# A change to a kernel

A Trainium2 kernel in raw Bass for eight cores. Each change is traced through the code before it is run; then its result is given, and at the end why.

## The inputs

From the reference program:

~~~python
kernel_name = 'mk_sandwich_d1_jaxref_1024_4cd6b0'
def setup_inputs(seed: int = 0):
    np.random.seed(seed)
    _w = jnp.asarray
    def _L0_attn_setup():
        import jax, jax.numpy as jnp
        import numpy as np
        B, N, QD = (4, 4096, 1024)
        HEADS, DIM_HEAD = (8, 64)
        HID = HEADS * DIM_HEAD
        SCALE = DIM_HEAD ** (-0.5)
        key = jax.random.key(seed)
        ks = jax.random.split(key, 6)
        s_in = 1.0 / np.sqrt(QD)
        s_h = 1.0 / np.sqrt(HID)
        return {'x': jax.random.normal(ks[0], (B, N, QD), dtype=jnp.float32), 'Wq': jax.random.uniform(ks[1], (QD, HID), jnp.float32, -s_in, s_in), 'Wk': jax.random.uniform(ks[2], (QD, HID), jnp.float32, -s_in, s_in), 'Wv': jax.random.uniform(ks[3], (QD, HID), jnp.float32, -s_in, s_in), 'Wo': jax.random.uniform(ks[4], (HID, QD), jnp.float32, -s_h, s_h), 'bo': jax.random.uniform(ks[5], (QD,), jnp.float32, -s_h, s_h)}
    _L0_attn_in = _L0_attn_setup()
    def _L0_ffn_setup():
        import jax, jax.numpy as jnp
        import numpy as np
        TOP_K = 2
        key = jax.random.key(seed)
        ks = jax.random.split(key, 8)
        B, S, D = (2, 2048, 1024)
        N_r, N_s = (16, 2)
        u = jax.random.normal(ks[0], (B, S, D), dtype=jnp.float32)
        centroids = jax.random.normal(ks[1], (N_r, D), dtype=jnp.float32)
        expert_biases = jnp.zeros((N_r,), dtype=jnp.float32)
        Wr = jax.random.normal(ks[2], (N_r, D, D), dtype=jnp.float32) * (1.0 / np.sqrt(D))
        br = jax.random.normal(ks[3], (N_r, D), dtype=jnp.float32) * 0.01
        Ws = jax.random.normal(ks[4], (N_s, D, D), dtype=jnp.float32) * (1.0 / np.sqrt(D))
        bs = jax.random.normal(ks[5], (N_s, D), dtype=jnp.float32) * 0.01
        return {'u': u, 'centroids': centroids, 'expert_biases': expert_biases, 'Wr': Wr, 'br': br, 'Ws': Ws, 'bs': bs}
    _L0_ffn_in = _L0_ffn_setup()
    _d = {
        "L0_attn_x": _L0_attn_in["x"],
        "L0_attn_Wq": _L0_attn_in["Wq"],
        "L0_attn_Wk": _L0_attn_in["Wk"],
        "L0_attn_Wv": _L0_attn_in["Wv"],
        "L0_attn_Wo": _L0_attn_in["Wo"],
        "L0_attn_bo": _L0_attn_in["bo"],
        "L0_ffn_centroids": _L0_ffn_in["centroids"],
        "L0_ffn_expert_biases": _L0_ffn_in["expert_biases"],
        "L0_ffn_Wr": _L0_ffn_in["Wr"],
        "L0_ffn_br": _L0_ffn_in["br"],
        "L0_ffn_Ws": _L0_ffn_in["Ws"],
        "L0_ffn_bs": _L0_ffn_in["bs"],
    }
    _x0 = _d["L0_attn_x"]
    _d["L0_attn_x"] = jax.random.normal(jax.random.fold_in(jax.random.key(seed), 1), (8, 4096, 1024), dtype=_x0.dtype)
    del _x0
    return _d
~~~

## The kernel

This version passes the check below. Parts that the changes do not touch are left out, as marked.

~~~python
from contextlib import contextmanager
import numpy as np
import ml_dtypes
import concourse.bass as bass
import concourse.mybir as mybir
from concourse.bass_utils import run_bass_kernel_spmd
F32 = mybir.dt.float32
BF16 = mybir.dt.bfloat16
U32 = mybir.dt.uint32
I32 = mybir.dt.int32
AF = mybir.ActivationFunctionType
ALU = mybir.AluOpType
AX = mybir.AxisListType
N_CORES = 8
NTOK = 4096
D = 1024
P = 128
NT = NTOK // P
NG = NT // 4
HEADS = 8
DH = 64
HID = 512
SCALE = DH ** -0.5
NE = 16
NSH = 2
EPS = 1e-5
# ... lines 27 to 33 stand in the diff
        self.lists = {k: [] for k in "PVAGS"}
        self.count = {}
        self.token = {}
# ... lines 37 to 39 left out
    def put(self, eng, key, fn, chan=None, n=1):
        chan, step = (chan, 16 * n) if chan else (eng, 1)
        self.count[chan] = self.count.get(chan, 0) + step
        assert key not in self.token, key
        self.token[key] = (chan, self.count[chan])
        self.lists[eng].append((fn, chan, step))
    def wait(self, e, *key):
        chan, value = self.token[key]
        mark = (self.now, chan)
        if self.seen.get(mark, 0) < value:
            self.seen[mark] = value
            e.wait_ge(self.sem[chan], value)
# ... lines 52 to 64 left out
    for reg, (c, _) in zip(regs, cols):
# ... lines 66 to 75 left out
def build_nc():
# ... lines 77 to 84 left out
    bo = ext("bo", [P, D])
    cen = ext("cen", [P, 8 * NE])
    ebi = ext("ebi", [P, NE])
    wr = ext("wr", [NE, P, WSZ])
    ws = ext("ws", [NSH, P, WSZ])
    brr = ext("brr", [NE, D])
    bss = ext("bss", [NSH, D])
# ... lines 92 to 98 left out
    wbf = internal("wbf", [NE + 1, P, WSZ], BF16)
    ud = internal("ud", [NTOK, D], BF16)
    lst = internal("lst", [NBLK * P, 2], BF16)
    yr = internal("yr", [2 * NTOK, D], F32)
    gtd = internal("gtd", [NE + NSH, NTOK], BF16)
    size = 212736
    base, _ = nc.bump_sbuf(size, "left", align_bytes=128)
    AT = nc.alloc_sbuf_tensor_at
    def at(name, shape, dt, off):
        return AT(name, shape, dt, offset=base + off)
    XH = 0
    WB = 131072
    V8 = WB + 3 * 16384
    CN = V8 + 8192
    xh = [at(f"xh{t}", [P, D], F32, XH + t * 4096) for t in range(NT)]
    cur = [CN]
    def const(name, shape, dt):
        n = int(np.prod(shape[1:])) * (2 if dt == BF16 else 4)
        t = at(name, shape, dt, cur[0])
        cur[0] += (n + 31) // 32 * 32
        return t
    sq = const("sq", [P, 4 * P], BF16)
    eye = sq[:, 0:P]
    upper = sq[:, P:2 * P]
    ones = sq[:, 2 * P:3 * P]
    rows3 = sq[:, 3 * P:4 * P]
    ct = const("ct", [P, 8 * NE], BF16)
    ebr = const("ebr", [P, NE], F32)
    cst = const("cst", [P, 80], F32)
    iota16 = cst[:, 0:16]
    ebase = cst[:, 16:32]
# ... lines 130 to 136 left out
    gate = const("gate", [P, 2 * NT], F32)
    cA = const("cA", [P, NT], F32)
    nm2 = const("nm2", [P, NT], F32)
    rs2 = const("rs2", [P, NT], F32)
# ... lines 141 to 152 left out
    ssb = const("ssb", [P, 4], F32)
# ... lines 154 to 159 stand in the diff
    mx = const("mx", [P, 32], F32)
# ... lines 161 to 165 left out
    Mc = const("Mc", [P, 80], BF16)
    M4 = const("M4", [P, 64], BF16)
# ... lines 168 to 173 left out
    TM = (cur[0] + 127) // 128 * 128
    assert TM + 17408 <= size, TM
    OV = RES * 4096
# ... lines 177 to 186 left out
    Mb = at("Mb", [P, 4 * D], BF16, V8)
    qs = [at(f"qs{i}", [P, HID], F32, TM + i * 2048) for i in range(2)]
    qe = [at(f"qe{i}", [P, HID], F32, TM + 4096 + i * 2048) for i in range(2)]
    qn = [at(f"qn{i}", [P, HID], BF16, TM + 8192 + i * 1024) for i in range(2)]
    Esb = at("Esb", [P, 512], F32, TM + 10240)
# ... lines 192 to 198 stand in the diff
    uT = [at(f"uT{i}", [P, D], BF16, TM + i * 2048) for i in range(2)]
    wsa = at("wsa", [P, D], F32, TM + 4096)
    wsb = at("wsb", [P, D], F32, TM + 8192)
    wsc = at("wsc", [P, D], BF16, TM + 12288)
    gts = at("gts", [NE, 512], BF16, TM + 16384)
# ... lines 204 to 219 stand in the diff
    pa = [PA(f"pa{i}", [P, 1024], F32) for i in range(2)]
    pm = [pa[0][:, 0:512], pa[0][:, 512:1024], pa[1][:, 0:512], pa[1][:, 512:1024]]
    pT = [PA(f"pT{i}", [P, 1024], BF16) for i in range(2)]
    pkf = PA("pkf", [P, 1024], F32)
    pK = [pkf[:, i * 512:(i + 1) * 512].bitcast(BF16) for i in range(2)]
    psr = pkf[:, 0:512]
    last_row = []
    Q = Queues()
    put, wait = Q.put, Q.wait
    class Ring:
# ... lines 230 to 236 left out
        def bank(self, key):
            return self.users[key][0]
# ... lines 239 to 242 left out
    rT = Ring(2)
# ... lines 244 to 253 stand in the diff
            e.memset(Mc[:], 0.0)
# ... lines 255 to 262 left out
    def X(t):
        def f(e):
            if t >= RES + 4:
                wait(e, "H", t - 4)
            if t >= 8:
                wait(e, "X", t - 8)
            return [e.dma_start(out=xt(t)[:], in_=xin[t * P:(t + 1) * P, :])]
        put("S", ("X", t), f, f"d_x{t % 8}")
# ... lines 271 to 296 left out
        def f(e):
            wait(e, "RS", g)
            if t >= 2:
                wait(e, "TH", t - 2)
            return e.tensor_scalar(hb[t % 2][:], xt(t)[:], ag[g % 2][:, 2 * i:2 * i + 1],
                                   rs[g % 2][:, i:i + 1], ALU.subtract, ALU.mult)
        put("V", ("H", t), f)
    def TH(t):
        key = ("TH", t)
# ... lines 306 to 318 left out
        def f(e):
            wait(e, "TH", t)
            if g >= 2:
                wait(e, "Q", 4 * (g - 2) + 3)
            o = hT[g % 2][:].rearrange("p (k n) -> p k n", k=8)[:, :, i * P:(i + 1) * P]
            return e.copy(o, pT[rT.bank(("TH", t))][:].rearrange("p (k n) -> p k n", k=8))
        put("A", ("EH", t), f)
    def K(g, c):
        key = ("K", g, c)
# ... lines 328 to 372 left out
        def f(e):
            wait(e, "TK", g, 3)
            if g >= 1:
                wait(e, "E", g - 1)
            return e.copy(ek[h][:], pK[h])
# ... lines 378 to 380 left out
        key = ("V", t)
# ... lines 382 to 393 left out
        def f(e):
            wait(e, "V", t)
            if t >= 4:
                wait(e, "E", t // 4 - 1)
            return e.copy(vb[t % 4][:], pm[rM.bank(("V", t))])
        put("A", ("EV", t), f)
    def E(g):
        key = ("E", g)
# ... lines 402 to 416 left out
        def f(e):
            wait(e, "DK", g)
            wait(e, "EU", g - 1)
            return e.activation(alk[:], dmk[:], AF.Exp)
# ... lines 421 to 439 left out
        key = ("Q", t)
# ... lines 441 to 465 left out
        def f(e):
            wait(e, "QS", t)
            if t >= 2:
                wait(e, "QN", t - 2)
            return e.activation(qe[t % 2][:], qs[t % 2][:], AF.Exp)
        put("A", ("QE", t), f)
    def QR(t):
        def f(e):
            wait(e, "QE", t)
            if t >= 2:
                wait(e, "QN", t - 2)
            e.tensor_reduce(qsm[t % 2][:].rearrange("p (h o) -> p h o", o=1), heads(qe[t % 2][:]), AX.X, ALU.add)
            e.drain()
            return e.reciprocal(rq[t % 2][:], qsm[t % 2][:])
        put("V", ("QR", t), f)
    def QN(t):
        def f(e):
            wait(e, "QR", t)
            if t >= 2:
                wait(e, "TQ", t - 2)
            return e.tensor_tensor(heads(qn[t % 2][:]), heads(qe[t % 2][:]), over(rq[t % 2][:]), ALU.mult)
        put("G", ("QN", t), f)
    def TQ(t):
        key = ("TQ", t)
        rT.take(key, ("EQ", t))
        def f(e):
            wait(e, "QN", t)
            rT.free(e, key)
            for c in range(4):
                m = e.transpose(pT[rT.bank(key)][:, c * P:(c + 1) * P], qn[t % 2][:, c * P:(c + 1) * P], eye)
            return m
        put("P", key, f)
    def EQ(t):
        def f(e):
# ... lines 500 to 515 stand in the diff
        for t in range(4):
# ... lines 517 to 535 stand in the diff
                QR(p[3])
# ... lines 537 to 539 left out
            KM(g, 0)
# ... lines 541 to 546 stand in the diff
            if n:
                ST(n[1])
            KM(g, 1)
# ... lines 550 to 561 stand in the diff
                ST(n[3])
# ... lines 563 to 567 left out
            if g:
# ... lines 569 to 596 stand in the diff
                TH(n[3])
# ... lines 598 to 619 stand in the diff
            EQ(t[1])
# ... lines 621 to 624 left out
        QR(t)
# ... lines 626 to 641 stand in the diff
            e.drain()
            for c in range(4):
                for h in range(2):
                    r = slice(h * DH, (h + 1) * DH)
                    k = slice(c * P + h * DH, c * P + (h + 1) * DH)
# ... lines 647 to 652 stand in the diff
            wait(e, "CX")
            rT.free(e, key)
            for c in range(4):
                m = e.transpose(pT[rT.bank(key)][:, c * P:(c + 1) * P], ctx[:, c * P:(c + 1) * P], eye)
# ... lines 657 to 662 stand in the diff
                rM.take(mk, ("ME", c, o))
# ... lines 664 to 669 left out
                put("P", mk, mm)
# ... lines 671 to 679 stand in the diff
            e.drain()
            e.tensor_tensor(bof[:], bof[:], bo3[:], ALU.subtract)
            e.drain()
            e.tensor_copy(bo3[32:64, :], bof[32:64, :])
            e.tensor_copy(bo3[64:96, :], bof[64:96, :])
            e.drain()
            e.tensor_tensor(bof[64:96, :], bof[64:96, :], bo3[64:96, :], ALU.subtract)
            e.drain()
            return e.tensor_copy(bo3[64:96, :], bof[64:96, :])
# ... lines 689 to 704 stand in the diff
                wait(e, "Y", t - 2)
# ... lines 706 to 713 left out
    def S1(t):
        def f(e):
            wait(e, "W", t)
            if t >= 2:
                wait(e, "R1", t - 2)
# ... lines 719 to 724 left out
    def R1(t):
        def f(e):
            wait(e, "S1", t)
            if t >= 2:
                wait(e, "Y", t - 2)
            e.activation(lv[t % 2][:, 0:1], ag[t % 2][:, 1:2], AF.Ln, bias=epsc[:])
            e.drain()
            return e.activation(rs[t % 2][:, 0:1], lv[t % 2][:, 0:1], AF.Exp, scale=-0.5)
        put("A", ("R1", t), f)
    def Y(t):
        def f(e):
# ... lines 736 to 739 left out
            e.scalar_tensor_tensor(xh[t][:], pa[t % 2][:], rs[t % 2][:, 0:1], xh[t][:], ALU.mult, ALU.add,
                                   accum_out=sml[t % 2][:, 0:1])
# ... lines 742 to 744 left out
    def SQ(t):
# ... lines 746 to 756 left out
    def U(t):
        def f(e):
            wait(e, "SQ", t)
            return e.tensor_scalar(ub[t % 8][:], xh[t][:], nm2[:, t:t + 1], rs2[:, t:t + 1], ALU.add, ALU.mult)
        put("V", ("U", t), f)
    def TU(t):
        key = ("TU", t)
        rT.take(key, ("EU2", t))
        def f(e):
            wait(e, "U", t)
            rT.free(e, key)
            for k in range(8):
                m = e.transpose(pT[rT.bank(key)][:, k * P:(k + 1) * P], ub[t % 8][:, k * P:(k + 1) * P], eye)
            return m
        put("P", key, f)
    def EU2(t):
        def f(e):
            wait(e, "TU", t)
            if t >= 2:
                wait(e, "SC", t - 2)
            return e.copy(uT[t % 2][:], pT[rT.bank(("TU", t))][:])
        put("A", ("EU2", t), f)
    def SC(t):
        b, i = divmod(t, 4)
        def f(e):
            wait(e, "EU2", t)
            if t == 0:
# ... lines 784 to 790 stand in the diff
            return m
        put("P", ("SC", t), f)
    def g4(ap):
        return ap.rearrange("p (i c) -> p i c", i=4)
    def bc(ap):
        return ap.rearrange("p (i o) -> p i o", o=1).to_broadcast([P, 4, 16])
    def bt(ap):
        return ap.rearrange("p (o c) -> p o c", o=1).to_broadcast([P, 4, 16])
    def RA(b):
        def f(e):
            wait(e, "SC", 4 * b + 3)
            if b == 0:
                wait(e, "ebr")
# ... lines 804 to 819 left out
        def f(e):
            wait(e, "RA", b)
            if b >= 1:
                wait(e, "RB", b - 1)
            return e.activation(e4[:], d4[:], AF.Exp)
        put("A", ("RX", b), f)
    def RB(b):
        def f(e):
# ... lines 828 to 842 left out
            e.drain()
# ... lines 844 to 847 left out
            e.drain()
            for i in range(4):
                m = e.tensor_tensor(Mc[:, 16 * (i + 1):16 * (i + 2)], Mc[:, 16 * i:16 * (i + 1)],
                                    M4[:, 16 * i:16 * (i + 1)], ALU.add)
                e.drain()
            e.tensor_tensor(g4(rt1[:]), g4(oh[0][:]), bc(gate[:, 8 * b:8 * b + 4]), ALU.mult)
            e.tensor_tensor(g4(rt2[:]), g4(oh[1][:]), bc(gate[:, 8 * b + 4:8 * b + 8]), ALU.mult)
            e.drain()
            return e.tensor_tensor(Gb[:], rt1[:], rt2[:], ALU.add)
        put("V", ("RB", b), f)
# ... lines 858 to 863 stand in the diff
    def TG(b):
        key = ("TG", b)
        rT.take(key, ("EG", b))
        def f(e):
            wait(e, "RB", b)
            rT.free(e, key)
            for i in range(4):
                m = e.transpose(pT[rT.bank(key)][0:NE, i * P:(i + 1) * P], Gb[:, i * 16:(i + 1) * 16], eye)
            return m
        put("P", key, f)
    def EG(b):
        def f(e):
            wait(e, "TG", b)
            if b >= 1:
                wait(e, "GD", b - 1)
            return e.copy(gts[:], pT[rT.bank(("TG", b))][0:NE, 0:512])
# ... lines 880 to 883 left out
        put("S", ("GD", b), g, "d_gd")
    def RC(b):
        def f(e):
            wait(e, "RK", b)
            e.tensor_tensor(g4(s4[:]), g4(psr[:, 64:128]), bt(ebase), ALU.add)
            e.drain()
            e.tensor_tensor(rt1[:], s4[:], oh[0][:], ALU.mult)
            e.tensor_tensor(rt2[:], s4[:], oh[1][:], ALU.mult)
            e.drain()
            e.tensor_reduce(posf[:, 0:4].rearrange("p (i o) -> p i o", o=1), g4(rt1[:]), AX.X, ALU.add)
            e.tensor_reduce(posf[:, 4:8].rearrange("p (i o) -> p i o", o=1), g4(rt2[:]), AX.X, ALU.add)
            e.drain()
            return e.tensor_copy(pos[:, 8 * b:8 * b + 8], posf[:])
        put("V", ("RC", b), f)
    def UO(t):
        def f(e):
            wait(e, "U", t)
            return [e.dma_start(out=ud[t * P:(t + 1) * P, :], in_=ub[t % 8][:])]
        put("S", ("UO", t), f, f"d_u{t % 8}")
    def SCAT(b):
        def f(e):
            wait(e, "RC", b)
# ... lines 906 to 911 left out
                bounds_check=last_row[0], oob_is_err=False) for k in range(2) for i in range(4)]
# ... lines 913 to 983 stand in the diff
        T = s4[:, 16:32]
        S = s4[:, 32:48]
        A = s4[:, 48:64]
        B = d4[:, 0:16]
        ohx = d4[:, 16:32]
# ... lines 989 to 1003 stand in the diff
            e.tensor_tensor(big.rearrange("p (a c) -> p a c", a=16),
# ... lines 1005 to 1054 left out
        key = ("TL",)
        rT.take(key, ("TX",))
        def tl(e):
            wait(e, "LI")
            rT.free(e, key)
            l2 = lt[:].rearrange("p (c d) -> p c d", d=2)
            for d in range(2):
# ... lines 1062 to 1067 stand in the diff
            dr = e.drain
# ... lines 1069 to 1076 left out
            return e.tensor_tensor(uidx[:], low[:], big[:, 0:80], ALU.add)
# ... lines 1078 to 1084 stand in the diff
                for t in range(NT - 8, NT):
                    wait(e, "UO", t)
# ... lines 1087 to 1100 stand in the diff
                return [e.dma_start(out=wfull[:, bass.ds(off, WSZ)],
                                    in_=wbf[bass.ds(exp, 1), :, :].rearrange("a p c -> (a p) c"), cond=new)]
        put("S", ("LD", j), f, f"d_ld{j % 4}")
    def XG(j):
        def f(e):
            if j == 0:
                wait(e, "TX")
# ... lines 1108 to 1120 stand in the diff
        def f(e):
# ... lines 1122 to 1128 stand in the diff
        def f(e):
            wait(e, "TX2", j)
            if j == 0:
                wait(e, "TX")
            if j >= 2:
                wait(e, "MM2", j - 2)
# ... lines 1135 to 1139 left out
    def MM2(j):
        def f(e, o):
            wait(e, "EX", j)
            if o == 0:
                if j < 3:
                    wait(e, "LD0", j)
# ... lines 1146 to 1153 left out
        def f0(e):
            f(e, 0)
            with from_table(nc, e, "PE", tabi, j, ((0, 2 * WSZ),)) as (off,):
                for o in range(2):
# ... lines 1158 to 1162 left out
                    if o == 0:
                        m.then_inc(Q.sem["P"], 1)
# ... lines 1165 to 1167 left out
        put("P", ("MM2", j), f0)
# ... lines 1169 to 1175 stand in the diff
                return e.copy(ro[j % 3][:, s], pa[j % 2][:, s])
            return e.tensor_copy(ro[j % 3][:, s], pa[j % 2][:, s])
        put("A" if o == 0 else "V", ("EO", j, o), f)
    def YS(j):
        def f(e):
            wait(e, "EO", j, 0)
            wait(e, "EO", j, 1)
            return [e.indirect_dma_start(
                out=yr[:], out_offset=bass.IndirectOffsetOnAxis(ap=yidx[:, j:j + 1], axis=0),
# ... lines 1185 to 1205 stand in the diff
            MM2(j)
            EO(j, 0)
            EO(j, 1)
# ... lines 1209 to 1214 stand in the diff
                wait(e, "YS", NSLOT - 1)
                wait(e, "YS", NSLOT - 2)
                wait(e, "YS", NSLOT - 3)
            if t >= 2:
                wait(e, "TS", t - 2)
            return e.tensor_scalar(ub2[t % 2][:], xh[t][:], nm2[:, t:t + 1], rs2[:, t:t + 1], ALU.add, ALU.mult)
        put("V", ("UR", t), f)
    def TS(t):
        key = ("TS", t)
        rT.take(key, ("ES", t))
        def f(e):
            wait(e, "UR", t)
            rT.free(e, key)
            for k in range(8):
                m = e.transpose(pT[rT.bank(key)][:, k * P:(k + 1) * P], ub2[t % 2][:, k * P:(k + 1) * P], eye)
            return m
        put("P", key, f)
# ... lines 1232 to 1247 stand in the diff
                wait(e, "BSX")
                wait(e, "EO", NSLOT - 1, 0)
                wait(e, "EO", NSLOT - 1, 1)
            if t >= 2:
                wait(e, "C1", t - 2)
            for o in range(2):
# ... lines 1254 to 1294 stand in the diff
        put("V", ("C3", t), h)
    def RF(t):
# ... lines 1297 to 1325 stand in the diff
        put("G", ("O", t), g)
        def h(e):
            wait(e, "O", t)
            return [e.dma_start(out=out[t * P:(t + 1) * P, :], in_=zo[t % 2][:])]
        put("S", ("OUT", t), h, f"d_o{t % 2}")
    def last_pass():
        def gtx_f(e):
            wait(e, "GD", NG - 1)
# ... lines 1334 to 1365 stand in the diff
            wait(e, "OUT", NT - 1)
            return e.drain()
# ... lines 1368 to 1370 left out
        def f(e):
            wait(e, "set")
            return e.memset(hv[:], 0.5)
# ... lines 1374 to 1386 left out
    for name in Q.count:
        Q.sem[name] = nc.alloc_semaphore("s_" + name)
    with nc.Block() as block:
        @block.sync
        def _(e):
            Q.emit("S", e)
        @block.gpsimd
        def _(e):
# ... lines 1395 to 1399 left out
        def _(e):
            Q.emit("P", e)
        @block.vector
        def _(e):
# ... lines 1404 to 1460 left out
~~~

## The check

Each version is built for the chip and then run in the instruction-level simulator with its race detector on. The run must end, and the outputs must be finite and agree with the reference within bounds. A version can fail by a data race, a semaphore race, a deadlock, NaN or inf, wrong values, a read of memory that it has not written, or a refusal by the build. The simulator fills memory that was never written with NaN and refuses most reads of bytes that still belong to an earlier tile.

## Change 1, to the kernel above

~~~diff
--- before.py
+++ after.py
@@ -27,7 +27,8 @@
 CAP = NTOK // P
 NBLK = (NE + 2) * CAP
 NSLOT = 2 * NTOK // P + NE - 1
-RES = 20
+RES = 16
+NCH = (NE - 3) * 8
 WSZ = 8 * D
 class Queues:
     def __init__(self):
@@ -154,6 +155,7 @@
     nqm = [const(f"nqm{i}", [P, 8], F32) for i in range(2)]
     qsm = [const(f"qsm{i}", [P, 8], F32) for i in range(2)]
     rq = [const(f"rq{i}", [P, 8], F32) for i in range(2)]
+    fb = [const(f"fb{i}", [P, 4], F32) for i in range(2)]
     sml = [const(f"sml{i}", [P, 16], F32) for i in range(2)]
     RO = cur[0]
     s4 = const("s4", [P, 64], F32)
@@ -192,7 +194,9 @@
     ctx = at("ctx", [P, 512], BF16, TM + 12288)
     ctxT = at("ctxT", [P, 512], BF16, TM + 13312)
     bo3 = at("bo3", [P, D], BF16, TM + 14336)
-    bof = at("bof", [P, D], F32, OV + 16384)
+    bof = at("bof", [P, D], F32, WB + 32768)
+    fst = [at(f"fst{i}", [P, D], F32, OV + 49152 + i * 4096) for i in range(3)]
+    bst = [at(f"bst{i}", [P, D], BF16, OV + 61440 + i * 2048) for i in range(2)]
     qT = [at(f"qT{t}", [P, HID], BF16, WB + (t * 1024 if t < 16 else 32768 + (t - 16) * 1024))
           for t in range(NT)]
     ub = [at(f"ub{i}", [P, D], BF16, WB + 16384 + i * 2048) for i in range(8)]
@@ -204,16 +208,15 @@
     uidx = at("uidx", [P, 80], U32, TM + 16384)
     yidx = at("yidx", [P, 80], U32, TM + 16704)
     wfull = at("wfull", [P, 3 * WSZ], BF16, WB)
-    xs = [at(f"xs{i}", [P, D], BF16, V8 + i * 2048) for i in range(3)]
+    xs = [at(f"xs{i}", [P, D], BF16, V8 + i * 2048) for i in range(4)]
     xsT = [at(f"xsT{i}", [P, D], BF16, TM + i * 2048) for i in range(2)]
     ro = [at(f"ro{i}", [P, D], F32, TM + 4096 + i * 4096) for i in range(3)]
-    r1 = [at(f"r1_{i}", [P, D], F32, WB + i * 4096) for i in range(3)]
-    r2 = [at(f"r2_{i}", [P, D], F32, WB + 32768 + i * 4096) for i in range(3)]
+    rr = [at(f"rr{i}", [P, D], F32, WB + (i * 4096 if i < 4 else 32768)) for i in range(5)]
+    zo = [at(f"zo{i}", [P, D], F32, WB + 36864 + i * 4096) for i in range(2)]
+    uT2 = [at(f"uT2_{i}", [P, D], BF16, WB + 45056 + i * 2048) for i in range(2)]
     gtx = at("gtx", [NE + NSH, NTOK], BF16, V8)
-    acc = [at(f"acc{i}", [P, D], F32, TM + i * 4096) for i in range(2)]
-    ub2 = [at(f"ub2_{i}", [P, D], BF16, TM + 8192 + i * 2048) for i in range(2)]
-    uT2 = [at(f"uT2_{i}", [P, D], BF16, TM + 12288 + i * 2048) for i in range(2)]
-    zo = [at(f"zo{i}", [P, D], F32, WB + (12288 if i == 0 else 45056)) for i in range(2)]
+    acc = [at(f"acc{i}", [P, D], F32, TM + i * 4096) for i in range(3)]
+    ub2 = [at(f"ub2_{i}", [P, D], BF16, TM + 12288 + i * 2048) for i in range(2)]
     brx = at("brx", [NE + NSH, D], BF16, RO)
     assert TM + 17408 <= size, (TM, size)
     PA = nc.alloc_psum_tensor
@@ -244,10 +247,15 @@
     rM = Ring(4)
     def setup():
         put("S", ("sq",), lambda e: [e.dma_start(out=sq[:], in_=sq_in[:])], "d_sq")
+        for t in range(4):
+            X(t)
         put("S", ("cst",), lambda e: [e.dma_start(out=cst[:], in_=cst_in[:])], "d_cst")
         put("S", ("ent",), lambda e: [e.dma_start(out=ent[:], in_=ent_in[:])], "d_ent")
+        put("S", ("ebr",), lambda e: [e.dma_start(out=ebr[:], in_=ebi[:])], "d_ebr")
+        for t in range(4, 8):
+            X(t)
+        put("S", ("bof",), lambda e: [e.dma_start(out=bof[:], in_=bo[:])], "d_bof")
         put("S", ("lst",), lambda e: [e.dma_start(out=lst[:], in_=blank[:])], "d_lst")
-        put("S", ("ebr",), lambda e: [e.dma_start(out=ebr[:], in_=ebi[:])], "d_ebr")
         def v0(e):
             e.memset(epsc[:], EPS)
             e.memset(ones16[:], 1.0)
@@ -500,16 +508,46 @@
             wait(e, "TQ", t)
             return e.copy(qT[t][:], pT[rT.bank(("TQ", t))][:, 0:512])
         put("A", ("EQ", t), f)
-    def prep(m):
-        def f(e):
-            if m >= 2:
-                wait(e, "V" if m < 12 else "W", (m - 2) // 2 * 4 + 3 if m < 12 else 4 * (m - 12) + 2)
-            return [e.dma_start(out=wbf[m].rearrange("p (a c) -> (p a) c", a=8),
-                                in_=wr[m].rearrange("p (a c) -> (p a) c", a=8))]
-        put("G", ("prep", m), f, f"d_p{m % 4}")
+    def chunk(n):
+        return wr[3 + n // 8][:, n % 8 * D:(n % 8 + 1) * D], wbf[3 + n // 8][:, n % 8 * D:(n % 8 + 1) * D]
+    def PL(n):
+        def f(e):
+            if n >= 3:
+                wait(e, "PX", n - 3)
+            return [e.dma_start(out=fst[n % 3][:], in_=chunk(n)[0])]
+        put("S", ("PL", n), f, f"d_pl{n % 3}")
+    def PX(n):
+        def f(e):
+            wait(e, "PL", n)
+            if n >= 2:
+                wait(e, "PS", n - 2)
+            if n % 2:
+                return e.tensor_copy(bst[n % 2][:], fst[n % 3][:])
+            return e.copy(bst[n % 2][:], fst[n % 3][:])
+        put("G" if n % 2 else "A", ("PX", n), f)
+    def PS(n):
+        def f(e):
+            wait(e, "PX", n)
+            return [e.dma_start(out=chunk(n)[1], in_=bst[n % 2][:])]
+        put("S", ("PS", n), f, f"d_ps{n % 2}")
+    todo = [0]
+    def prep():
+        n = todo[0]
+        todo[0] += 1
+        if n == 0:
+            PL(0)
+            PL(1)
+        if n + 2 < NCH:
+            PL(n + 2)
+        PX(n)
+        if n:
+            PS(n - 1)
+        if n == NCH - 1:
+            PS(n)
+    def X4(g, i):
+        if 4 * g + 8 + i < NT:
+            X(4 * g + 8 + i)
     def first_pass():
-        for t in range(16):
-            X(t)
         for t in range(4):
             ST(t)
         RS(0)
@@ -517,19 +555,11 @@
             H(t)
             TH(t)
             EH(t)
-        prep(0)
-        prep(1)
+        B3()
         for g in range(NG):
             n = [4 * g + 4 + i for i in range(4)] if g + 1 < NG else []
             p = [4 * g - 4 + i for i in range(4)] if g else []
             t = [4 * g + i for i in range(4)]
-            for i in range(4):
-                if 16 + 4 * g + i < NT:
-                    X(16 + 4 * g + i)
-            if g >= 1:
-                for m in range(2 + (g - 1) * 2, 2 + g * 2):
-                    if m < 12:
-                        prep(m)
             K(g, 0)
             if p:
                 TQ(p[2])
@@ -541,6 +571,7 @@
             if p:
                 EQ(p[2])
             KE(g, 0)
+            prep()
             K(g, 1)
             if p:
                 TQ(p[3])
@@ -550,12 +581,14 @@
             if p:
                 EQ(p[3])
             KE(g, 1)
+            prep()
             K(g, 2)
             TK(g, 0)
             if n:
                 ST(n[2])
             KM(g, 2)
             KE(g, 2)
+            prep()
             K(g, 3)
             TK(g, 1)
             if n:
@@ -569,28 +602,37 @@
                 AL(g)
             if n:
                 H(n[0])
+            X4(g, 0)
             EV(t[0])
+            prep()
             V(t[1])
             TK(g, 3)
             if n:
                 H(n[1])
                 TH(n[0])
+            X4(g, 1)
             EK(g, 0)
             EK(g, 1)
             if n:
                 EH(n[0])
             EV(t[1])
+            prep()
             V(t[2])
             if n:
                 TH(n[1])
                 H(n[2])
                 EH(n[1])
+            X4(g, 2)
+            if g == NG - 1:
+                WO()
             EV(t[2])
+            prep()
             V(t[3])
             if n:
                 TH(n[2])
                 H(n[3])
                 EH(n[2])
+            X4(g, 3)
             EV(t[3])
             QQ(t[0])
             if n:
@@ -598,22 +640,29 @@
                 EH(n[3])
             QS(t[0])
             QE(t[0])
+            prep()
             QQ(t[1])
             E(g)
             QS(t[1])
             QR(t[0])
             QN(t[0])
             QE(t[1])
+            prep()
             QQ(t[2])
             TQ(t[0])
             EU(g)
+            if g == NG - 1:
+                CX()
             QS(t[2])
             QR(t[1])
             QN(t[1])
             EQ(t[0])
             QE(t[2])
+            prep()
             QQ(t[3])
             TQ(t[1])
+            if g == NG - 1:
+                TC()
             QS(t[3])
             QR(t[2])
             QN(t[2])
@@ -626,16 +675,12 @@
         QN(t)
         TQ(t)
         EQ(t)
-    def middle():
-        def bof_f(e):
-            wait(e, "E", NG - 1)
-            wait(e, "Q", NT - 1)
-            return [e.dma_start(out=bof[:], in_=bo[:])]
-        put("S", ("bof",), bof_f, "d_bof")
+    def WO():
         def wo_f(e):
             wait(e, "K", NG - 1, 3)
             return [e.dma_start(out=wob[:], in_=wo[:])]
         put("G", ("wo",), wo_f, "d_wo")
+    def CX():
         def cx(e):
             e.drain()
             e.reciprocal(ssb[:], ssb[:])
@@ -647,6 +692,7 @@
                     m = e.tensor_scalar(ctx[r, k], Esb[r, k], ssb[r, c:c + 1], None, ALU.mult)
             return m
         put("V", ("CX",), cx)
+    def TC():
         key = ("TC",)
         rT.take(key, ("EC",))
         def tc(e):
@@ -657,6 +703,7 @@
             return m
         put("P", key, tc)
         put("V", ("EC",), lambda e: (wait(e, "TC"), e.tensor_copy(ctxT[:], pT[rT.bank(key)][:, 0:512]))[-1])
+    def middle():
         for c in range(4):
             for o in range(2):
                 mk = ("MM", c, o)
@@ -671,9 +718,12 @@
                 def me(e, c=c, o=o, mk=mk):
                     wait(e, *mk)
                     wait(e, "V", NT - 1)
-                    return e.tensor_scalar(Mb[:, c * D + o * 512:c * D + (o + 1) * 512], pm[rM.bank(mk)],
-                                           SCALE, None, ALU.mult)
-                put("V", ("ME", c, o), me)
+                    dst = Mb[:, c * D + o * 512:c * D + (o + 1) * 512]
+                    if o:
+                        return e.tensor_scalar(dst, pm[rM.bank(mk)], SCALE, None, ALU.mult)
+                    return e.activation(dst, pm[rM.bank(mk)], AF.Copy, scale=SCALE)
+                put("V" if o else "A", ("ME", c, o), me)
+    def B3():
         def b3(e):
             wait(e, "bof")
             e.tensor_copy(bo3[:], bof[:])
@@ -689,16 +739,17 @@
         put("V", ("B3",), b3)
     def X2(t):
         def f(e):
-            wait(e, "E", NG - 1)
-            wait(e, "B3")
-            if t >= RES + 4:
-                wait(e, "X2", t - 4)
+            wait(e, "Q", NT - 1)
+            if t >= RES + 12:
+                wait(e, "PS", NCH - 1)
+                wait(e, "PS", NCH - 2)
             return [e.dma_start(out=xh[t][:], in_=xin[t * P:(t + 1) * P, :])]
         put("S", ("X2", t), f, f"d_xx{t % 4}")
     def W(t):
         def f(e):
             wait(e, "EQ", t)
             if t == 0:
+                wait(e, "ME", 3, 0)
                 wait(e, "ME", 3, 1)
                 wait(e, "B3")
             if t >= 2:
@@ -784,7 +835,6 @@
                 wait(e, "ct")
             if b >= 1 and i == 0:
                 wait(e, "RA", b - 1)
-                wait(e, "RC", b - 1)
             for k in range(8):
                 m = e.matmul(psr[:, i * 16:(i + 1) * 16], uT[t % 2][:, k * P:(k + 1) * P],
                              ct[:, k * NE:(k + 1) * NE], start=(k == 0), stop=(k == 7))
@@ -858,6 +908,8 @@
     def RK(b):
         def f(e):
             wait(e, "RB", b)
+            if b >= 1:
+                wait(e, "RC", b - 1)
             e.matmul(psr[:, 64:128], upper, M4[:], start=True, stop=False)
             return e.matmul(psr[:, 64:128], ones, Mc[:, 0:64], start=False, stop=True)
         put("P", ("RK", b), f)
@@ -913,71 +965,87 @@
         put("G", ("SCAT", b), f, f"d_sc{b % 2}", 8)
     def WS(k):
         def la(e):
-            if k == 0:
+            if k >= 1:
+                wait(e, "WSD", k - 1)
+            else:
+                wait(e, "B3")
+                wait(e, "ME", 3, 0)
                 wait(e, "ME", 3, 1)
-                wait(e, "B3")
-            if k >= 1:
-                wait(e, "WSC", k - 1)
-            return [e.dma_start(out=wsa[:], in_=ws[0][:, k * D:(k + 1) * D])]
-        put("S", ("WSA", k), la, "d_wsa")
-        def lb(e):
-            return [e.dma_start(out=wsb[:], in_=ws[1][:, k * D:(k + 1) * D])]
-        put("S", ("WSB", k), lb, "d_wsb")
+            return [e.dma_start(out=o[:], in_=ws[i][:, k * D:(k + 1) * D]) for i, o in enumerate((wsa, wsb))]
+        put("S", ("WSA", k), la, "d_wsa", 2)
         def ad(e):
             wait(e, "WSA", k)
-            wait(e, "WSB", k)
-            return e.tensor_tensor(wsa[:], wsa[:], wsb[:], ALU.add)
-        put("G", ("WSD", k), ad)
-        def sc(e):
-            wait(e, "WSD", k)
             if k >= 1:
                 wait(e, "WSO", k - 1)
-            return e.tensor_scalar(wsc[:], wsa[:], 0.5, None, ALU.mult)
-        put("G", ("WSC", k), sc)
+            return e.tensor_tensor(wsc[:], wsa[:], wsb[:], ALU.add)
+        put("G", ("WSD", k), ad)
+    def WSO(k):
         def st(e):
-            wait(e, "WSC", k)
+            wait(e, "WSD", k)
             return [e.dma_start(out=wbf[NE][:, k * D:(k + 1) * D], in_=wsc[:])]
         put("S", ("WSO", k), st, "d_wso")
     def second_pass():
-        for t in range(RES, NT):
-            X2(t)
         W(0)
-        W(1)
-        S1(0)
-        R1(0)
-        for t in range(NT + 3):
-            if t + 1 < NT:
-                S1(t + 1)
-                R1(t + 1)
-            if t < NT:
-                Y(t)
-                SQ(t)
-            if t + 2 < NT:
-                W(t + 2)
-            if 1 <= t <= NT:
-                U(t - 1)
-                UO(t - 1)
-                TU(t - 1)
-                EU2(t - 1)
-            if 2 <= t <= NT + 1:
-                SC(t - 2)
-                if (t - 2) % 4 == 3:
-                    b = (t - 2) // 4
+        for s in range(NT + 6):
+            if 0 <= s - 3 < NT:
+                TU(s - 3)
+            if s + 1 < NT:
+                W(s + 1)
+            if 0 <= s - 3 < NT:
+                EU2(s - 3)
+            if s < NT:
+                S1(s)
+                R1(s)
+            if 0 <= s - 1 < NT:
+                Y(s - 1)
+                SQ(s - 1)
+            if 0 <= s - 2 < NT:
+                U(s - 2)
+                UO(s - 2)
+            if 0 <= s - 3 < NT:
+                SC(s - 3)
+            b, i = divmod(s - 7, 4)
+            if 0 <= b < NG:
+                if i == 0:
                     RA(b)
                     RX(b)
+                if i == 1:
                     RB(b)
                     RK(b)
                     TG(b)
                     EG(b)
+                if i == 2:
                     RC(b)
-                    if b < 8:
-                        WS(b)
-                    if b < 4:
-                        prep(12 + b)
                     SCAT(b)
+            if RES + s < RES + 12:
+                X2(RES + s)
+            for _ in range(2 if s % 2 else 1):
+                if todo[0] < NCH:
+                    prep()
+                    if todo[0] == NCH:
+                        for t in range(RES + 12, NT):
+                            X2(t)
+                        fill = [s]
+            if todo[0] == NCH and s > fill[0] and (s - fill[0]) % 2 == 1:
+                k = (s - fill[0]) // 2
+                if 1 <= k <= 8:
+                    WSO(k - 1)
+                if k < 8:
+                    WS(k)
+            if s == 20:
+                LD0(0)
+            if s == NT + 1:
+                LD0(2)
+        b = NG - 1
+        RC(b) if ("RC", b) not in Q.token else None
+        for k in range(8):
+            if ("WSA", k) not in Q.token:
+                WS(k)
+            if ("WSO", k) not in Q.token:
+                WSO(k)
     def tables():
         def cn(e):
-            wait(e, "RC", NG - 1)
+            wait(e, "RB", NG - 1)
             return e.matmul(psr[:, 128:144], ones, Mc[:, 64:80], start=True, stop=True)
         put("P", ("CN",), cn)
         n16 = s4[:, 0:16]
@@ -989,15 +1057,13 @@
         tmp = d4[:, 32:48]
         sc = [e4[:, i:i + 1] for i in range(24)]
         big = xsT[0][:].bitcast(F32)
-        lt = at("lt", [P, 2 * P], BF16, TM + 4096)
-        hi = at("hi", [P, 80], F32, TM + 4608)
-        low = at("low", [P, 80], F32, TM + 5120)
-        tf = at("tf", [P, 8], F32, TM + 5632)
+        lt = at("lt", [P, 2 * P], BF16, TM + 14336)
+        hi = at("hi", [P, 80], F32, TM + 14848)
+        low = at("low", [P, 80], F32, TM + 15168)
+        tf = at("tf", [P, 8], F32, TM + 15488)
         def tb(e):
             wait(e, "CN")
             wait(e, "SC", NT - 1)
-            wait(e, "WSC", 7)
-            wait(e, "WSO", 7)
             dr = e.drain
             e.tensor_copy(n16, psr[:, 128:144])
             dr()
@@ -1062,6 +1128,12 @@
                 m = e.transpose(pT[rT.bank(key)][:, d * 80:(d + 1) * 80], l2[0:80, :, d], eye[0:80, 0:80])
             return m
         put("P", key, tl)
+        def xz(e):
+            e.memset(xs[0][:], 0.0)
+            e.memset(xs[1][:], 0.0)
+            e.memset(xs[2][:], 0.0)
+            return e.memset(xs[3][:], 0.0)
+        put("V", ("XZ",), xz)
         def tx(e):
             wait(e, "TL")
             wait(e, "GD", NG - 1)
@@ -1078,7 +1150,6 @@
         put("V", ("TX",), tx)
     def LD0(n):
         def f(e):
-            wait(e, "prep", n)
             if n == 0:
                 wait(e, "W", 15)
             if n == 1:
@@ -1087,14 +1158,14 @@
                     wait(e, "TU", t)
             if n == 2:
                 wait(e, "W", NT - 1)
-            return [e.dma_start(out=wfull[:, n * WSZ:(n + 1) * WSZ], in_=wbf[n])]
-        put("S", ("LD0", n), f, f"d_l0{n}")
+            return [e.dma_start(out=wfull[:, n * WSZ:(n + 1) * WSZ], in_=wr[n])]
+        put("G", ("LD0", n), f, f"d_l0{n}")
     def LD(j):
         def f(e):
             if j == 1:
                 wait(e, "TB")
-                for m in range(12, NE):
-                    wait(e, "prep", m)
+                wait(e, "PS", NCH - 2)
+                wait(e, "PS", NCH - 1)
                 wait(e, "WSO", 7)
             wait(e, "MM2", j - 1)
             with from_table(nc, e, "SP", tabi, j, ((1, NE), (2, 2 * WSZ), (3, 1))) as (exp, off, new):
@@ -1108,13 +1179,13 @@
                 wait(e, "XZ")
                 for t in range(NT - 8, NT):
                     wait(e, "UO", t)
-            if j >= 3:
-                wait(e, "TX2", j - 3)
+            if j >= 4:
+                wait(e, "TX2", j - 4)
             return [e.indirect_dma_start(
-                out=xs[j % 3][:], out_offset=None, in_=ud[:],
+                out=xs[j % 4][:], out_offset=None, in_=ud[:],
                 in_offset=bass.IndirectOffsetOnAxis(ap=uidx[:, j:j + 1], axis=0),
                 bounds_check=last_row[2], oob_is_err=False)]
-        put("G", ("XG", j), f, f"d_xg{j % 3}")
+        put("G", ("XG", j), f, f"d_xg{j % 4}")
     def TX2(j):
         key = ("TX2", j)
         rT.take(key, ("EX", j))
@@ -1122,7 +1193,7 @@
             wait(e, "XG", j)
             rT.free(e, key)
             for k in range(8):
-                m = e.transpose(pT[rT.bank(key)][:, k * P:(k + 1) * P], xs[j % 3][:, k * P:(k + 1) * P], eye)
+                m = e.transpose(pT[rT.bank(key)][:, k * P:(k + 1) * P], xs[j % 4][:, k * P:(k + 1) * P], eye)
             return m
         put("P", key, f)
     def EX(j):
@@ -1169,7 +1240,10 @@
     def EO(j, o):
         def f(e):
             wait(e, "MM1" if o == 0 else "MM2", j)
-            if j >= 3:
+            if j < 3:
+                wait(e, "WSO", 7)
+                wait(e, "TX")
+            else:
                 wait(e, "YS", j - 3)
             s = slice(o * 512, (o + 1) * 512)
             if o == 0:
@@ -1185,21 +1259,15 @@
                 in_=ro[j % 3][:], in_offset=None, bounds_check=last_row[3], oob_is_err=False)]
         put("G", ("YS", j), f, f"d_ys{j % 3}")
     def experts():
-        for n in range(3):
-            LD0(n)
-        def xz(e):
-            wait(e, "W", NT - 1)
-            e.memset(xs[0][:], 0.0)
-            e.memset(xs[1][:], 0.0)
-            return e.memset(xs[2][:], 0.0)
-        put("V", ("XZ",), xz)
-        XG(0)
-        XG(1)
+        LD0(1)
+        for j in range(3):
+            XG(j)
+        BR()
         TX2(0)
         EX(0)
         for j in range(NSLOT):
-            if j + 2 < NSLOT:
-                XG(j + 2)
+            if j + 3 < NSLOT:
+                XG(j + 3)
             if j + 1 < NSLOT:
                 TX2(j + 1)
                 EX(j + 1)
@@ -1209,6 +1277,16 @@
             YS(j)
             if j + 1 < NSLOT:
                 LD(j + 1)
+    def BR():
+        def brx_f(e):
+            wait(e, "TX")
+            return [e.dma_start(out=brx[0:NE, :], in_=brr[:])]
+        put("G", ("BRX",), brx_f, "d_brx")
+        put("G", ("BSX",), lambda e: [e.dma_start(out=brx[NE:NE + NSH, :], in_=bss[:])], "d_bsx")
+    def slots_done(e):
+        for j in range(NSLOT - 4, NSLOT):
+            wait(e, "LD", j)
+        wait(e, "MM2", NSLOT - 1)
     def UR(t):
         def f(e):
             if t == 0:
@@ -1232,16 +1310,16 @@
     def ES(t):
         def f(e):
             wait(e, "TS", t)
+            if t == 0:
+                slots_done(e)
             if t >= 2:
                 wait(e, "SH", t - 2)
-            return e.copy(uT2[t % 2][:], pT[rT.bank(("TS", t))][:])
+            return e.activation(uT2[t % 2][:], pT[rT.bank(("TS", t))][:], AF.Copy, scale=0.5)
         put("A", ("ES", t), f)
     def SH(t):
         def f(e):
             wait(e, "ES", t)
             if t == 0:
-                for j in range(NSLOT - 3, NSLOT):
-                    wait(e, "LD", j)
                 wait(e, "GTX")
                 wait(e, "GTH")
                 wait(e, "BRX")
@@ -1254,41 +1332,42 @@
                 b = pa[t % 2][:, o * 512:(o + 1) * 512]
                 e.matmul(b, gtx[:, t * P:(t + 1) * P], brx[:, o * 512:(o + 1) * 512], start=True, stop=False)
                 for k in range(8):
-                    m = e.matmul(b, uT2[t % 2][:, k * P:(k + 1) * P], wfull[:, WSZ + k * D + o * 512:WSZ + k * D + (o + 1) * 512],
+                    m = e.matmul(b, uT2[t % 2][:, k * P:(k + 1) * P],
+                                 wfull[:, WSZ + k * D + o * 512:WSZ + k * D + (o + 1) * 512],
                                  start=False, stop=(k == 7))
             return m
         put("P", ("SH", t), f)
-    def RG(t):
-        b, i = divmod(t, 4)
-        def f(e):
-            if t == 0:
+    def RG(t, k):
+        n = 2 * t + k
+        def f(e):
+            if n == 0:
+                slots_done(e)
                 for j in range(NSLOT - 3, NSLOT):
                     wait(e, "YS", j)
-                    wait(e, "LD", j)
-                wait(e, "MM2", NSLOT - 1)
+            if n >= 5:
+                wait(e, "C2" if (n - 5) % 2 else "C1", (n - 5) // 2)
+            return [e.dma_start(out=rr[n % 5][:], in_=yr[k * NTOK + t * P:k * NTOK + (t + 1) * P, :])]
+        put("S", ("RG", t, k), f, f"d_rg{n % 5}")
+    def CC(t):
+        b, i = divmod(t, 4)
+        a = acc[t % 3]
+        def f(e):
+            wait(e, "SH", t)
+            wait(e, "RG", t, 0)
             if t >= 3:
-                wait(e, "C2", t - 3)
-            return [e.dma_start(out=o[t % 3][:], in_=yr[k * NTOK + t * P:k * NTOK + (t + 1) * P, :])
-                    for k, o in enumerate((r1, r2))]
-        put("S", ("RG", t), f, f"d_rg{t % 3}", 2)
-    def C1(t):
-        b, i = divmod(t, 4)
-        def f(e):
-            wait(e, "SH", t)
-            wait(e, "RG", t)
-            if t >= 2:
-                wait(e, "Z", t - 2)
-            return e.scalar_tensor_tensor(acc[t % 2][:], r1[t % 3][:], gate[:, 8 * b + i:8 * b + i + 1], pa[t % 2][:],
+                wait(e, "Z", t - 3)
+            return e.scalar_tensor_tensor(a[:], rr[2 * t % 5][:], gate[:, 8 * b + i:8 * b + i + 1], pa[t % 2][:],
                                           ALU.mult, ALU.add)
         put("V", ("C1", t), f)
         def g(e):
-            e.drain()
-            return e.scalar_tensor_tensor(acc[t % 2][:], r2[t % 3][:], gate[:, 8 * b + 4 + i:8 * b + 5 + i],
-                                          acc[t % 2][:], ALU.mult, ALU.add)
+            wait(e, "RG", t, 1)
+            wait(e, "C1", t)
+            return e.scalar_tensor_tensor(a[:], rr[(2 * t + 1) % 5][:], gate[:, 8 * b + 4 + i:8 * b + 5 + i],
+                                          a[:], ALU.mult, ALU.add)
         put("V", ("C2", t), g)
         def h(e):
-            e.drain()
-            e.scalar_tensor_tensor(acc[t % 2][:], xh[t][:], rs2[:, t:t + 1], acc[t % 2][:], ALU.mult, ALU.add,
+            wait(e, "C2", t)
+            e.scalar_tensor_tensor(a[:], xh[t][:], rs2[:, t:t + 1], a[:], ALU.mult, ALU.add,
                                    accum_out=sml[t % 2][:, 0:1])
             e.drain()
             return e.tensor_scalar(sml[t % 2][:, 1:2], sml[t % 2][:, 0:1], -1.0 / D, None, ALU.mult)
@@ -1297,29 +1376,29 @@
         def f(e):
             wait(e, "C3", t)
             s = sml[t % 2]
-            e.activation(pkf[:], acc[t % 2][:], AF.Square, bias=s[:, 1:2], accum_out=s[:, 2:3])
+            e.activation(pkf[:], acc[t % 3][:], AF.Square, bias=s[:, 1:2], accum_out=s[:, 2:3])
             e.drain()
             e.activation(s[:, 3:4], s[:, 2:3], AF.Ln, bias=epsc[:], scale=1.0 / D)
             e.drain()
             return e.activation(s[:, 4:5], s[:, 3:4], AF.Exp, scale=-0.5)
         put("A", ("RF", t), f)
+    def BF(t):
         def g(e):
             wait(e, "RF", t)
             s = sml[t % 2]
-            return e.tensor_scalar(s[:, 5:6], s[:, 1:2], s[:, 4:5], cA[:, t:t + 1], ALU.mult, ALU.subtract)
+            if t >= 2:
+                wait(e, "Z", t - 2)
+            return e.tensor_scalar(fb[t % 2][:, 0:1], s[:, 1:2], s[:, 4:5], cA[:, t:t + 1], ALU.mult, ALU.subtract)
         put("V", ("BF", t), g)
     def Z(t):
         def f(e):
             wait(e, "BF", t)
             if t >= 2:
                 wait(e, "OUT", t - 2)
-            if t == 0:
-                wait(e, "MM2", NSLOT - 1)
-                for j in range(NSLOT - 3, NSLOT):
-                    wait(e, "LD", j)
             s = sml[t % 2]
-            return e.activation(zo[t % 2][:], acc[t % 2][:], AF.Identity, bias=s[:, 5:6], scale=s[:, 4:5])
+            return e.activation(zo[t % 2][:], acc[t % 3][:], AF.Identity, bias=fb[t % 2][:, 0:1], scale=s[:, 4:5])
         put("A", ("Z", t), f)
+    def O(t):
         def g(e):
             wait(e, "Z", t)
             return e.tensor_tensor(zo[t % 2][:], zo[t % 2][:], xh[t][:], ALU.add)
@@ -1334,32 +1413,35 @@
             wait(e, "TX2", NSLOT - 1)
             return [e.dma_start(out=gtx[0:NE, :], in_=gtd[0:NE, :])]
         def gth(e):
-            wait(e, "TX2", NSLOT - 1)
             return [e.dma_start(out=gtx[NE:NE + NSH, :], in_=gtd[NE:NE + NSH, :])]
         put("S", ("GTX",), gtx_f, "d_gtx")
         put("S", ("GTH",), gth, "d_gth")
-        def brx_f(e):
-            for j in range(NSLOT - 3, NSLOT):
-                wait(e, "YS", j)
-            return [e.dma_start(out=brx[0:NE, :], in_=brr[:])]
-        put("G", ("BRX",), brx_f, "d_brx")
-        put("G", ("BSX",), lambda e: [e.dma_start(out=brx[NE:NE + NSH, :], in_=bss[:])], "d_bsx")
-        RG(0)
-        RG(1)
-        UR(0)
-        TS(0)
-        ES(0)
-        for t in range(NT):
-            if t + 2 < NT:
-                RG(t + 2)
-            if t + 1 < NT:
-                UR(t + 1)
-                TS(t + 1)
-                ES(t + 1)
-            SH(t)
-            C1(t)
-            RF(t)
-            Z(t)
+        for t in range(2):
+            RG(t, 0)
+            RG(t, 1)
+            UR(t)
+            TS(t)
+            ES(t)
+        SH(0)
+        UR(2)
+        for s in range(NT + 2):
+            if s + 2 < NT:
+                RG(s + 2, 0)
+                RG(s + 2, 1)
+                TS(s + 2)
+                ES(s + 2)
+            if s + 1 < NT:
+                SH(s + 1)
+            if s < NT:
+                CC(s)
+            if 0 <= s - 1 < NT:
+                RF(s - 1)
+                BF(s - 1)
+            if s + 3 < NT:
+                UR(s + 3)
+            if 0 <= s - 2 < NT:
+                Z(s - 2)
+                O(s - 2)
         def end(e):
             wait(e, "HD")
             wait(e, "OUT", NT - 2)
~~~

### Trace

1. Diff in order. RES 20 to 16 and NCH = 13*8 = 104. New `fb` consts. `bof` goes to WB+32768; `fst`/`bst` sit at OV+49152..OV+65536; `xs` has 4 buffers. `rr`, `zo`, `uT2`, `acc` and `ub2` are laid out anew. `setup` interleaves the `X` loads with `ebr` and `bof`. `prep` becomes PL/PX/PS in chunks on `d_pl`/`d_ps`. `B3`, `WO`, `CX` and `TC` move into `first_pass`. ME is split over A and V. X2 has new waits; its channel is `d_xx{t%4}`. SC loses its RC wait and RK gains one. WS drops its 0.5, which ES gains. `second_pass` is re-pipelined. CN waits RB. `lt/hi/low/tf` and XZ move. LD0 loads f32 `wr` on G. EO, GTX, BR, RG, CC, RF, BF, Z, O and `last_pass` are rescheduled.

2. Do `fst`/`bst` fit? OV = 16*4096 = 65536. `fst` spans 114688..126976 and `bst` 126976..131072, exactly xh[28..31]. X2(28) and later run `wait(e, "PS", NCH - 1)` and `wait(e, "PS", NCH - 2)`. PS(103) and PS(102) follow every PX, so the overlay is closed.

3. Prep count. `first_pass` calls `prep()` 9 times per g, so 72. `second_pass` does 1 on even s and 2 on odd s: 30 by s=19, the 31st at s=20, the 32nd at s=21. `fill = [21]`. WS(k) comes at s = 22+2k, so WS(7) is at s=36. WSO(7) is left to the tail loop. All tokens exist and none is put twice.

4. Prep ring. PL(n) waits PX(n-3), which waited PL(n-3), so `d_pl{n%3}` has one DMA in flight. PS(n) waits PX(n), which waited PS(n-2), so `d_ps{n%2}` is also ordered. PX(0) finds PL(0) and PL(1) queued ahead. No cycle appears: X(20) on S waits H(16), already put on V, and PX on A waits only for earlier S entries.

5. `bof` against qT[16..19]. Both use WB+32768..36864. EQ(16) follows TQ(16), QN(16) and QR(16), and QR(16) comes after B3 in V's queue; its V count includes B3's increment. No conflict. `bo3` at TM+14336 is apart from qs, qe, qn, Esb, ctx and ctxT.

6. Does X2 overwrite live first-pass data? It now has only `wait(e, "Q", NT - 1)`; the old B3 wait also covered ME. X2(16+s) is put at step s after UO(s-2). From s=2 on, S has blocked on U(0), which follows W(0) and its waits for ME(3,0) and ME(3,1). Only X2(16) and X2(17), at OV..OV+8192, lack that cover. The lines placing `wob` and the `xt` slots are left out, so nothing is charged here.

7. The semaphore of X2. The channel is `f"d_xx{t % 4}"`, so X2(16), X2(20), X2(24) and X2(28) all add 16 to `d_xx0`, with tokens 16, 32, 48 and 64. The old code had `if t >= RES + 4: wait(e, "X2", t - 4)`. The new code keeps only the Q wait, and from t=28 the two PS waits. Is X2(20) ordered behind X2(16)'s completion some other way? On S, X2(16) is issued at s=0 and X2(20) at s=4. Between them stand UO(0..2), which wait U(0..2), and PL/PS, which wait for PX. None reads xh[16]. Its first use is Y(16), put at s=17. Even X2(24) at s=8 and X2(27) at s=11 precede that use.

8. Consequence of step 7. Several DMAs add to `d_xx0`, and a wait for X2(16) means `d_xx0 >= 16`. The Trainium skill's DMA page says that a DMA's increments come from up to 16 engines that finish independently, and that two DMAs in flight on one semaphore can fill each other's count. It also denies that completion is FIFO per issuing engine. Could the wait be absent? The waits inside Y are among lines 736 to 739, left out, but xh[16] is read there, and some wait on that DMA is needed. If S issues X2(20) without knowing X2(16) complete, that wait can be met by X2(20)'s increments. The residues 1, 2 and 3 behave alike. This is a semaphore race if nothing orders X2(20) behind X2(16).

9. The psr bank. SC writes psr[:,0:64]; RK writes and RC reads psr[:,64:128]; all share the single bank of `pkf[:, 0:512]`. SC(4b+4) still waits RA(b). For b=0: RK(0) is on P at s=8, SC(6) on P at s=9, and RC(0) on V at s=9. SC(6) waits EU2(6), and its `i == 0` waits do not apply. Nothing orders SC(6) against RC(0)'s read. The bytes are disjoint but bank and quadrants are equal, which the PSUM page calls a collision. CN, now waiting only `"RB", NG - 1`, can likewise meet RC(7). A second fault, of bank granularity only. Accumulation bits are safe, since each group on P is contiguous.

10. Expert stage. xs[3] ends at V8+8192; XG(j) waits TX2(j-4), which waited XG(j-4), so `d_xg{j%4}` is sound. XZ follows tb on V, and tb waited SC(31), after W(31) on P, so Mb is dead. EO for j<3 waits WSO 7 and TX before writing `ro` over wsa, wsb, wsc and lt. LD0's f32 to bf16 cast is issued from G, where casting DMAs are allowed. Chunks cover experts 3..15 while 0..2 come straight from `wr`.

11. Last pass. rr[n%5]: RG waits C1 or C2 of (n-5)//2, the matching reader (n=5 reuses n=0, read by C1(0)). acc[t%3] waits Z(t-3). `ES` scales by 0.5, balancing the undivided sum in wsc. GTH issues behind GTX's wait on S. Nothing is found here.

12. Weighing. The `d_xx` sharing arises at s=4 on every schedule, earlier than the RC/SC bank overlap at s=9, and may leave a wait that another DMA's increments can meet. The bank overlap ranks second, as a data race. The forecast is a semaphore race on `d_xx0`.

Verdict before the run: it fails with a semaphore race (chance of passing: 12 in 100).

### Result

The version failed with a data race.

~~~text
PsumBankConflict: PSUM bank conflict (core 0): PE WRITE(pkf) and the earlier DVE READ(pkf) both use PSUM bank 6, partitions 0-31, and nothing orders them: the earlier instruction is DVE instruction #484 and engine PE is only synchronized with DVE instructions through #482.
Prior Instruction I-17723 : DVE TensorTensor out=[dt.float32@s4_115_set:[[64, 128], [1, 64]]] in=[dt.float32@pkf_set+64:[[1024, 128], [1, 64]], dt.float32@cst_78_set+16:[[80, 128], [0, 4], [1, 16]]] op=AluOpType.add 
Current Instruction I-5316 :  PE Matmult out=[dt.float32@pkf_set+32:[[1024, 128], [1, 16]]] in=[dt.bfloat16@ct_76_set:[[128, 128], [1, 16]], dt.bfloat16@uT0_209_set:[[1024, 128], [1, 128]]] start_tensor_calc=True stop_tensor_calc=False tile_size=(128, 128) tile_position=(0, 0) 
~~~

## Trying a fix

Step 9 found this fault. PE's write at `pkf_set+32` is SC's `i == 2` group; DVE #484 is RC's add reading columns 64 to 127, and PE knows DVE only through #482. SC needs RC's completion there, and CN needs RC(7). Step 7's `d_xx` sharing is mended too.

~~~diff
--- before.py
+++ after.py
@@ -741,4 +741,6 @@
         def f(e):
             wait(e, "Q", NT - 1)
+            if t >= RES + 4:
+                wait(e, "X2", t - 4)
             if t >= RES + 12:
                 wait(e, "PS", NCH - 1)
@@ -834,4 +836,6 @@
             if t == 0:
                 wait(e, "ct")
+            if b >= 1 and i == 2:
+                wait(e, "RC", b - 1)
             if b >= 1 and i == 0:
                 wait(e, "RA", b - 1)
@@ -1046,5 +1050,5 @@
     def tables():
         def cn(e):
-            wait(e, "RB", NG - 1)
+            wait(e, "RC", NG - 1)
             return e.matmul(psr[:, 128:144], ones, Mc[:, 64:80], start=True, stop=True)
         put("P", ("CN",), cn)
~~~

RC(b) waits RK(b), which precedes SC(4b+6) on P, so the new wait orders the bank both ways without a cycle: everything ahead of RC(b) on V needs only work put before SC(4b+6). CN follows RC(7) likewise. Each X2 now follows the previous load on its channel, an earlier entry of S. The remaining risk is a later fault, hidden so far, in the expert stage or last pass, whose waits partly rest on left-out lines. Chance of passing: 77 in 100.

The patched version passed the check.

The run confirms the forecast: the check passes, not run on a chip. The patch cures the fault by ordering SC(4b+6) and CN behind RC; SC(4b+4) and SC(4b+5) still run before RC(b), ordered by RK(b) between them, while SC(4b+6) loses its overlap with it. RK's own `wait(e, "RC", b - 1)` is redundant. The CN and X2 hunks were not run alone; the X2 one also gives up part of the loads' freedom.

## Why change 1 failed

The rule that decides is in the message and in the Trainium skill's PSUM page: two engines are ordered by bank and quadrant, not by column. Before the change SC(4b+4) waited RC(b), and the later SCs followed it on the PE.

A chip would be harmed whenever the two overlap in time: that page gives measured error 1004 for a PE write against a VectorE read, and wrong data for colliding readers.

The trace in hindsight. Step 9 found the exact pair, but belittled it as "A second fault, of bank granularity only". Step 12 then ranked it below the `d_xx` sharing, saying that it "arises at s=4 on every schedule". Putting X2(20) in the queue is not a failure: step 8 itself tied the fault to a wait in Y(16), put at s = 17, well after SC(6) and RC(0) at s = 9. Comparing those two places would have reversed the ranking.

The patched version restores X2's wait, so neither run shows whether step 8's "This is a semaphore race" would have been reported; the wait for X2(16) that it rests on stands in lines left out. By the DMA page, several DMAs in flight on one semaphore can satisfy a wait early on a chip.

Step 9's other suspicion, CN against RC(7), was sound by the same rule, though no message names it. The patched version closes it with `wait(e, "RC", NG - 1)`.

To carry over. When a pipelining change drops a PE wait on a VectorE reader of PSUM, check every later PE write to the reader's bank and quadrants until some wait orders the PE behind the reader, even in disjoint columns. Rank a race by where its conflicting access or wait stands, not by where the shared resource is first touched.
